# A change to a kernel

A Trainium2 kernel in raw Bass. Each change is traced through the code before it is run; then its result is given, and at the end why.

## The inputs

From the reference program:

~~~python
kernel_name = 'mk_adj_resnorm_d2_adj_r2_095f83'
~~~

The reference program's inputs, by name, type and shape:

~~~text
x: float32 [32, 256, 128]
adj: float32 [256, 256]
L0_gnn_W1: float32 [128, 128]
L0_gnn_b1: float32 [128]
L0_gnn_W2: float32 [128, 128]
L0_gnn_b2: float32 [128]
L1_gnn_Wg0: float32 [128, 128]
L1_gnn_bg0: float32 [128]
L1_gnn_Wg1: float32 [128, 128]
L1_gnn_bg1: float32 [128]
L1_gnn_Wih: float32 [4, 512, 128]
L1_gnn_Whh: float32 [4, 512, 128]
L1_gnn_bih: float32 [4, 512]
L1_gnn_bhh: float32 [4, 512]
~~~

## The kernel

This version passes the check below. Parts that the changes do not touch are left out, as marked.

~~~python
from contextlib import ExitStack
import concourse.bass as bass
from concourse import mybir
ALU = mybir.AluOpType
ACT = mybir.ActivationFunctionType
F32 = mybir.dt.float32
AX_X = mybir.AxisListType.X
P = 128
T = 2
N = T * P
LN_EPS = 1e-5
# ... lines 12 to 23 stand in the diff
        self.engine.wait_ge(self.sem, self.base + self.n)
def spectral_lstm_kernel(nc, x, adj, W1, b1, W2, b2, Wg0, bg0, Wg1, bg1, Wih, Whh, bih, bhh, out, DEBUG=None):
    B = x.shape[0]
    with ExitStack() as ctx:
        def sb(name, shape, dt=F32):
            return ctx.enter_context(nc.sbuf_tensor(name, shape, dt))
# ... lines 30 to 45 stand in the diff
        UT = sb("UT", [P, T, N])
        S = sb("S", [P, T, N])
        rowA = sb("rowA", [P, N])
        rowB = sb("rowB", [P, N])
        rowC = sb("rowC", [P, N])
# ... lines 51 to 83 stand in the diff
        rF = sb("rF", [P, T, N])
        rB = sb("rB", [P, T, N])
        Z = sb("Z", [P, T, N])
        ZT = sb("ZT", [P, T, N])
        lam = sb("lam", [P, T])
# ... lines 89 to 112 left out
        bias = sb("bias", [P, 16])
# ... lines 114 to 153 left out
        (x_loaded, w_loaded, gw_loaded, wT_ready, wT_saved, bias_ready, rsum_ready, rsum_saved, xst_ready, xT_ready,
# ... lines 155 to 157 left out
         x2_stats, x2_root, out_ready, y_used, fin_link, prod_ready) = [sem(n) for n in (
# ... lines 159 to 164 left out
        consts = sem("consts")
# ... lines 166 to 170 left out
        colsum_ready = sem("colsum_ready")
# ... lines 172 to 187 stand in the diff
        hh_link = sem("hh_link")
        diag_ready = sem("diag_ready")
        drow_ready = sem("drow_ready")
        ms_link = sem("ms_link")
        tw_link = sem("tw_link")
        vec_link = sem("vec_link")
        amax_ready = sem("amax_ready")
        alam_ready = sem("alam_ready")
# ... lines 196 to 203 left out
        gram_saved = sem("gram_saved")
# ... lines 205 to 217 stand in the diff
            sp.dma_start(adj_sb[:], adj.rearrange("(t p) n -> p t n", p=P)).then_inc(loaded_adj, 16)
# ... lines 219 to 222 left out
            for k in range(C):
                sp.dma_start(bg0_row[:, k, :], bg0.unsqueeze(0)).then_inc(w_loaded, 16)
            sp.dma_start(bg1_row[:], bg1.unsqueeze(0)).then_inc(w_loaded, 16)
# ... lines 226 to 240 left out
            if DEBUG:
# ... lines 242 to 247 left out
                sp.dma_start(o[:, 0, 1024:1280], d_row[:]).then_inc(stored, 16)
                sp.dma_start(o[:, 1, 1024:1280], e_row[:]).then_inc(stored, 16)
                sp.dma_start(o[:, 0, 1280:1282], lo[:]).then_inc(stored, 16)
                sp.wait_ge(stored, 16 * 7)
        @block.gpsimd
        def _(pool):
# ... lines 254 to 280 stand in the diff
                        nc.gpsimd.tensor_tensor(QT[:, t, :], QT[:, t, :], qtmp[:, t, :],
# ... lines 282 to 288 stand in the diff
                                     banks[4 + k % 4][:, :], ACT.Copy).then_inc(wT_saved, 1)
            act.wait_ge(rsum_ready, 2)
            nc.scalar.activation(bias[:], banks[3][:, 256:272], ACT.Copy).then_inc(rsum_saved, 1)
            for k in range(2):
# ... lines 293 to 309 stand in the diff
                    nc.scalar.activation(xst[:, t, :], xs[:, t, bass.ds(c * CW, CW)], ACT.Copy).then_inc(xst_ready, 1)
# ... lines 311 to 313 left out
                for t in range(T):
                    act.wait_ge(G_ready, c * T + t + 1)
                    nc.scalar.activation(G[:, t, bass.ds(c * CW, CW)], banks[3 + t][:, :],
                                         ACT.Copy).then_inc(G_saved, 1)
            act.wait_ge(Znorm_ready, 1)
            nc.scalar.activation(zr[:, 0:2], nsq[:], ACT.Sqrt).then_inc(Zroot_ready, 1)
            with act.Fori(0, CHUNKS) as c:
                for t in range(T):
                    act.wait_ge(aggb_ready, 1 + c * T + t + 1)
# ... lines 323 to 328 left out
            nc.scalar.activation(rsq[:], MV[:, :, :, 1], ACT.Sqrt, bias=eps_col[:, 0:1]).then_inc(x1_root, 1)
            with act.Fori(0, CHUNKS) as c:
# ... lines 331 to 345 left out
                for k, (wd, step, _, _, shape) in enumerate(JOBS):
                    act.wait_ge(gates_ready, c * NJ + k + 1)
                    for g_, fn in ((0, ACT.Sigmoid), (2, ACT.Tanh), (1, ACT.Sigmoid), (3, ACT.Sigmoid)):
                        if g_ == 1 and step == 0:
                            continue
                        nc.scalar.activation(shaped(gates[k % 2][:, g_, :], shape),
                                             shaped(banks[4 * (k % 2) + g_][:, :], shape), fn,
                                             bias=bias[:, 4 * (wd - 1) + g_:4 * (wd - 1) + g_ + 1]
# ... lines 354 to 357 left out
            act.wait_ge(x2_stats, 1)
# ... lines 359 to 365 stand in the diff
                    ins = nc.tensor.transpose(banks[t][:, s * P:(s + 1) * P], adj_sb[:, s, t * P:(t + 1) * P],
# ... lines 367 to 383 left out
            def over_rows(out_ap, lhs, rhs, t0):
                for t in range(t0, T):
                    ins = nc.tensor.matmul(out_ap, lhs(t), rhs(t), start=(t == t0), stop=(t == T - 1))
                return ins
# ... lines 388 to 390 left out
            for t in range(T):
                ins = nc.tensor.matmul(banks[3][0:1, 0:N], ones[:, 0:1], adjT[:, t, :], start=(t == 0),
                                       stop=(t == T - 1))
# ... lines 394 to 424 stand in the diff
                    pe.wait_ge(xst_ready, c * T + t + 1)
# ... lines 426 to 429 left out
                for t in range(T):
                    pe.wait_ge(xT_saved, c * T + t + 1)
                    if t == 0:
                        pe.wait_ge(G_saved, 1 + c * T)
                    for b in range(C):
                        ins = nc.tensor.matmul(banks[3 + t][:, b * P:(b + 1) * P], xT[:, t, b * P:(b + 1) * P],
# ... lines 436 to 443 stand in the diff
                    ins = nc.tensor.transpose(banks[t][:, s * P:(s + 1) * P], Z[:, s, t * P:(t + 1) * P], ident[:])
# ... lines 445 to 452 left out
            square(2, QT, ZT).then_inc(Uraw_ready, 1)
            square(3, ZT, QT).then_inc(Uraw_ready, 1)
# ... lines 455 to 460 left out
            with pe.Fori(0, CHUNKS) as c:
                pe.wait_ge(aggb_ready, 1 + c * T)
# ... lines 463 to 476 left out
                pe.wait_ge(y_used, 1 + c * T)
# ... lines 478 to 491 left out
            with pe.Fori(0, CHUNKS) as c:
# ... lines 493 to 510 left out
                pe.wait_ge(x2_ready, 1 + c * T)
# ... lines 512 to 542 left out
        @block.vector
# ... lines 544 to 551 stand in the diff
                V.tensor_copy(adjT[:, t, :], banks[t][:, 0:N]).then_inc(adjT_saved, 1)
# ... lines 553 to 556 left out
            V.tensor_tensor(msk[:], S[:], I_, ALU.mult).then_inc(S_ready, 1)
# ... lines 558 to 563 left out
            V.tensor_scalar(rowB[:], rowA[:], TINY, None, ALU.max).then_inc(deg_ready, 1)
# ... lines 565 to 570 left out
            link(V.tensor_scalar(rowB[:], rowA[:], 0.0, None, ALU.is_gt))
            link(V.tensor_tensor(rowD[:], rowD[:], rowB[:], ALU.mult))
            for t in range(T):
                link(V.tensor_tensor(wk[:, t, :], I_[:, t, :], rowD[:], ALU.mult))
# ... lines 575 to 639 stand in the diff
            link(V.tensor_scalar(e2s[:], e2s[:], FLOOR, -1.0, ALU.max, ALU.mult))
            link(V.tensor_scalar(e_row[:], NB[:], -1.0, None, ALU.mult))
# ... lines 642 to 644 left out
            link(V.tensor_scalar(rowA[:], d_row[:], -1.0, None, ALU.mult))
            link(V.tensor_tensor(rowA[:], rowA[:], d_row[:], ALU.max))
            link(V.tensor_tensor(rowB[:], e_row[:], NB[:], ALU.max))
            link(V.tensor_reduce(sm[:, 0:1], rowA[:], AX_X, ALU.max))
# ... lines 649 to 722 stand in the diff
                vec(V.tensor_scalar(msk[:, t, :], gam[:, t, :], moved[:, t:t + 1], None, ALU.is_le))
                vec(V.tensor_tensor_scan(out=wk[:, t, :], data0=msk[:, t, :], data1=msk[:, t, :], initial=0.0,
# ... lines 725 to 733 stand in the diff
                    vec(V.tensor_scalar(r_[:, t, :], r_[:, t, :], -3e38, 3e38, ALU.max, ALU.min))
                vec(V.tensor_tensor_scan(out=wk[:, t, ::-1], data0=rF[:, t, ::-1], data1=msk[:, t, ::-1],
                                         initial=0.0, op0=ALU.mult, op1=ALU.add))
                vec(V.tensor_tensor_scan(out=Z[:, t, :], data0=rB[:, t, :], data1=msk[:, t, :],
# ... lines 738 to 778 left out
            for side, eo, zo, do in ((1, -2, -2, -1), (2, 0, 1, 0)):
# ... lines 780 to 786 left out
                vec(V.scalar_tensor_tensor(out=jt[:, side], in0=jt[:, side], scalar=-1.0, in1=jt[:, side],
# ... lines 788 to 794 stand in the diff
            for side in (1, 2):
                vec(V.tensor_scalar(jt[:, side], jt[:, side], sm[:, 2:3], None, ALU.is_gt))
            vec(V.tensor_tensor(jt[:, 1], jt[:, 1], jt[:, 2], ALU.subtract))
# ... lines 798 to 831 left out
            def stats(chain, c):
                for t in range(T):
                    for b in range(C):
                        V.bn_stats(st6[:, t * C + b, :], xw[:, t, b * D:(b + 1) * D]).then_inc(chain.sem, 1)
                        chain.n += 1
                dve.wait_ge(chain.sem, chain.base + chain.n)
                for t in range(T):
                    V.tensor_scalar(xs[:, t, bass.ds(c * CW, CW)], xw[:, t, :], 1.0, None,
                                    ALU.mult).then_inc(chain.sem, 1)
                for i in range(T * C):
                    V.bn_aggr(mvc[:, i, :], st6[:, i, :]).then_inc(chain.sem, 1)
                chain.n += T + T * C
                dve.wait_ge(chain.sem, chain.base + chain.n)
# ... lines 845 to 849 left out
            with dve.Fori(0, CHUNKS) as c:
                net = Chain(dve, net_link, before + c * (T + STATS))
                for t in range(T):
                    dve.wait_ge(agg_ready, c * T + t + 1)
                    V.tensor_tensor(rl[:, t, :].rearrange("p (c d) -> p c d", c=C),
                                    banks[t][:, :].rearrange("p (c d) -> p c d", c=C), over_batches(b1_bc[:]),
                                    ALU.add).then_inc(aggb_ready, 1)
                for t in range(T):
                    dve.wait_ge(y_ready, c * T + t + 1)
                    here = xs[:, t, bass.ds(c * CW, CW)]
                    V.tensor_tensor(xw[:, t, :], here, banks[4 + t][:, :], ALU.add).then_inc(y_used, 1)
                    dve.wait_ge(y_used, 1 + c * T + t + 1)
# ... lines 862 to 864 left out
            V.tensor_copy(sm[:, 0:1], sm[:, 1:2]).then_inc(x1_stats, 1)
# ... lines 866 to 869 left out
            with dve.Fori(0, CHUNKS) as c:
# ... lines 871 to 899 left out
                for t in range(T):
                    dve.wait_ge(hT_ready, c * T + t + 1)
                    here = xs[:, t, bass.ds(c * CW, CW)]
                    V.tensor_tensor(xw[:, t, :], here, banks[4 + t][:, :], ALU.add).then_inc(x2_ready, 1)
                dve.wait_ge(x2_ready, 1 + (c + 1) * T)
                stats(fin, c)
                assert fin.n == FIN
            V.tensor_copy(sm[:, 0:1], sm[:, 1:2]).then_inc(x2_stats, 1)
            dve.wait_ge(x2_root, 1)
            V.reciprocal(rstd[:], rsq[:]).then_inc(x2_stats, 1)
# ... lines 910 to 934 left out
~~~

## The check

Each version is built for the chip and then run in the instruction-level simulator with its race detector on. The run must end, and the outputs must be finite and agree with the reference within bounds. A version can fail by a data race, a semaphore race, a deadlock, NaN or inf, wrong values, a read of memory that it has not written, or a refusal by the build. The simulator fills memory that was never written with NaN and refuses most reads of bytes that still belong to an earlier tile.

## Change 1, to the kernel above

~~~diff
--- before.py
+++ after.py
@@ -12,12 +12,17 @@
 TINY = 1e-30
 POINTS = 7
 ROUNDS = 9
-UNROLL = 15
+BIG = 1e38
 FLOOR = 1e-37
 DEFLATE = 8.0 * 2.0 ** -24
 class Chain:
     def __init__(self, engine, sem, base=0):
         self.engine, self.sem, self.base, self.n = engine, sem, base, 0
+    def post(self, ins):
+        self.n += 1
+        ins.then_inc(self.sem, 1)
+    def wait(self, n):
+        self.engine.wait_ge(self.sem, self.base + n)
     def __call__(self, ins):
         self.n += 1
         ins.then_inc(self.sem, 1)
@@ -30,16 +35,23 @@
         def sem(name):
             return ctx.enter_context(nc.semaphore(name))
         banks = [ctx.enter_context(nc.psum_tensor(f"bank{i}", [P, 512], F32)) for i in range(8)]
+        GR = 4
+        H = P // 2
         adj_sb = sb("adj_sb", [P, T, N])
         adjT = sb("adjT", [P, T, N])
         ident = sb("ident", [P, P])
         ones = sb("ones", [P, P])
         one_col = sb("one_col", [P, 1])
-        A_I = sb("A_I", [P, T, 2 * N])
-        mask_I = sb("mask_I", [P, T, 2 * N])
+        A = sb("A", [P, T, N + 1])
+        I_vec = sb("I_vec", [P, T, N + 1])
+        I_ = I_vec[:, :, 0:N]
+        vec_col = I_vec[:, :, N]
+        below = sb("below", [P, T, N + 1])
+        swap = sb("swap", [P, P])
+        pair = sb("pair", [P, P])
+        lower_half = sb("lower_half", [P, 1])
         QT = sb("QT", [P, T, N])
-        nodeidx = sb("nodeidx", [P, T])
-        tiny_col = sb("tiny_col", [P, 1])
+        eigidx = sb("eigidx", [P, GR])
         credit = sb("credit", [P, 6])
         eps_col = sb("eps_col", [P, 1])
         U = sb("U", [P, T, N])
@@ -51,33 +63,43 @@
         rowD = sb("rowD", [P, N])
         deg_col = sb("deg_col", [P, T])
         dinv_col = sb("dinv_col", [P, T])
-        ae = sb("ae", [P, T, 2])
-        sa = sb("sa", [P, 2])
+        sigma = sb("sigma", [P, 1])
         sgh = sb("sgh", [P, 1])
-        srt = sb("srt", [P, 1])
+        flag = sb("flag", [P, 1])
+        root = sb("root", [P, 1])
         sm = sb("sm", [P, 8])
         NB = sb("NB", [P, N])
-        v = sb("v", [P, T])
-        nrv = sb("nrv", [P, T])
+        junk = sb("junk", [P, T, N])
+        Aa = sb("Aa", [P, T])
+        p_col = sb("p_col", [P, T])
+        below_next = sb("below_next", [P, T])
+        parts = sb("parts", [P, 4, T])
+        base_col = sb("base_col", [P, T])
+        s2 = sb("s2", [P, 2, T])
         pv = sb("pv", [P, T])
-        px = sb("px", [P, T])
-        s2 = sb("s2", [P, T])
         qtmp = sb("qtmp", [P, T, N])
         d_row = sb("d_row", [P, N])
         e_row = sb("e_row", [P, N])
         e2s = sb("e2s", [P, N])
-        F = T * POINTS
+        F = GR * POINTS
         pts = sb("pts", [P, F])
-        dx = sb("dx", [P, N, F])
-        q = sb("q", [P, N, F])
-        rat = sb("rat", [P, max(F, 4)])
-        qc = sb("qc", [P, UNROLL, F])
+        dx = sb("dx", [P, H * 2, F])
+        q = sb("q", [P, H * 2, F])
+        inv = sb("inv", [P, F])
+        dd = sb("dd", [P, N])
+        e2d = sb("e2d", [P, N])
+        last = sb("last", [P, F])
+        gneg = sb("gneg", [P, F])
         frac = sb("frac", [P, POINTS])
         cnt = sb("cnt", [P, F])
-        lo = sb("lo", [P, T])
+        lo = sb("lo", [P, GR])
+        lamg = sb("lamg", [P, GR])
         width = sb("width", [P, 1])
-        moved = sb("moved", [P, T])
-        e2d = sb("e2d", [P, N, 2])
+        moved = sb("moved", [P, GR])
+        dx4 = dx[:].rearrange("p n f -> p (n f)")[:, 0:N * GR]
+        q4 = q[:].rearrange("p n f -> p (n f)")[:, 0:N * GR]
+        top = sb("top", [P, T, N])
+        bottom = sb("bottom", [P, T, N])
         gam = sb("gam", [P, T, N])
         msk = sb("msk", [P, T, N])
         wk = sb("wk", [P, T, N])
@@ -172,16 +194,21 @@
         deg_ready = sem("deg_ready")
         degroot_ready = sem("degroot_ready")
         L_ready = sem("L_ready")
-        col_ready = sem("col_ready")
-        norm_ready = sem("norm_ready")
+        a_ready = sem("a_ready")
+        arow_ready = sem("arow_ready")
         sigma_ready = sem("sigma_ready")
         root_ready = sem("root_ready")
         v_ready = sem("v_ready")
+        p_ready = sem("p_ready")
+        A_done = sem("A_done")
+        last_ready = sem("last_ready")
+        partner_ready = sem("partner_ready")
+        count_ready = sem("count_ready")
+        total_ready = sem("total_ready")
+        q_ready = sem("q_ready")
+        qswap_ready = sem("qswap_ready")
         nrv_ready = sem("nrv_ready")
         prow_ready = sem("prow_ready")
-        vrow_ready = sem("vrow_ready")
-        pv_ready = sem("pv_ready")
-        k_ready = sem("k_ready")
         qrow_ready = sem("qrow_ready")
         qtmp_ready = sem("qtmp_ready")
         QT_done = sem("QT_done")
@@ -205,13 +232,14 @@
         U_ready = sem("U_ready")
         U_saved = sem("U_saved")
         stored = sem("stored")
-        PHASES = [(0, P - 1, 0), (P - 1, N - 1, 1)]
-        HH = (19, 16)
-        MS_FIXED = 13
+        PHASES = [(k * 64, (k + 1) * 64, k * 64) for k in range(4)]
+        HH = (21, 18)
         def hh_before(j, t0):
-            return j * HH[0] if t0 == 0 else j * HH[1] + (P - 1) * (HH[0] - HH[1])
+            return j * HH[0] if t0 == 0 else j * HH[1] + P * (HH[0] - HH[1])
         def qtmp_before(j, t0):
-            return j * 2 if t0 == 0 else j + (P - 1)
+            return j * 2 if t0 == 0 else j + P
+        MS_LINKS = 2 * (P - 1) + 14
+        CONSTS = 8 + POINTS
         block = ctx.enter_context(nc.Block())
         @block.sync
         def _(sp):
@@ -254,27 +282,36 @@
             link = Chain(pool, pool_link)
             nc.gpsimd.memset(ones[:], 1.0).then_inc(consts, 1)
             nc.gpsimd.memset(one_col[:], 1.0).then_inc(consts, 1)
-            nc.gpsimd.memset(tiny_col[:], TINY).then_inc(consts, 1)
             nc.gpsimd.memset(eps_col[:], LN_EPS).then_inc(consts, 1)
             for k in range(POINTS):
                 nc.gpsimd.memset(frac[:, k:k + 1], (k + 1) / (POINTS + 1)).then_inc(consts, 1)
-            for i, ahead in enumerate((qrow_ready, qtmp_ready, G_saved, aggb_ready, y_used, x2_ready)):
+            for i, ahead in enumerate((A_done, qtmp_ready, G_saved, aggb_ready, y_used, x2_ready)):
                 nc.gpsimd.memset(credit[:, i:i + 1], 0.0).then_inc(ahead, 1)
             link(nc.gpsimd.memset(ident[:], 0.0))
             nc.gpsimd.affine_select(out=ident[:], in_=ident[:], compare_op=ALU.not_equal, fill=1.0, base=0,
                                     pattern=[[-1, P]], channel_multiplier=1).then_inc(consts, 1)
-            link(nc.gpsimd.memset(A_I[:, :, N:2 * N], 0.0))
-            nc.gpsimd.affine_select(out=A_I[:, :, N:2 * N], in_=A_I[:, :, N:2 * N], compare_op=ALU.not_equal,
-                                    fill=1.0, base=0, pattern=[[P, T], [-1, N]],
-                                    channel_multiplier=1).then_inc(consts, 1)
-            link(nc.gpsimd.memset(mask_I[:], 1.0))
-            nc.gpsimd.affine_select(out=mask_I[:, :, 0:N], in_=mask_I[:, :, 0:N], compare_op=ALU.is_gt,
-                                    fill=0.0, base=0, pattern=[[P, T], [-1, N]],
-                                    channel_multiplier=1).then_inc(consts, 1)
+            link(nc.gpsimd.memset(I_vec[:], 0.0))
+            nc.gpsimd.affine_select(out=I_, in_=I_, compare_op=ALU.not_equal, fill=1.0, base=0,
+                                    pattern=[[P, T], [-1, N]], channel_multiplier=1).then_inc(consts, 1)
+            link(nc.gpsimd.memset(below[:], 1.0))
+            nc.gpsimd.affine_select(out=below[:], in_=below[:], compare_op=ALU.is_gt, fill=0.0, base=0,
+                                    pattern=[[P, T], [-1, N + 1]], channel_multiplier=1).then_inc(consts, 1)
+            link(nc.gpsimd.memset(lower_half[:], 1.0))
+            nc.gpsimd.affine_select(out=lower_half[:], in_=lower_half[:], compare_op=ALU.is_gt, fill=0.0, base=H,
+                                    pattern=[[0, 1]], channel_multiplier=-1).then_inc(consts, 1)
+            link(nc.gpsimd.memset(swap[:], 0.0))
+            link(nc.gpsimd.affine_select(out=swap[:], in_=swap[:], compare_op=ALU.not_equal, fill=1.0, base=-H,
+                                         pattern=[[-1, P]], channel_multiplier=1))
+            link(nc.gpsimd.affine_select(out=swap[:], in_=swap[:], compare_op=ALU.not_equal, fill=1.0, base=H,
+                                         pattern=[[-1, P]], channel_multiplier=1))
+            link(nc.gpsimd.tensor_copy(pair[:], swap[:]))
+            nc.gpsimd.affine_select(out=pair[:], in_=pair[:], compare_op=ALU.not_equal, fill=1.0, base=0,
+                                    pattern=[[-1, P]], channel_multiplier=1).then_inc(consts, 1)
             link(nc.gpsimd.memset(QT[:], 0.0))
             nc.gpsimd.affine_select(out=QT[:], in_=QT[:], compare_op=ALU.not_equal, fill=1.0, base=0,
                                     pattern=[[P, T], [-1, N]], channel_multiplier=1).then_inc(QT_done, 1)
-            for j0, j1, t0 in PHASES:
+            for j0, j1, c0 in PHASES:
+                t0 = c0 // P
                 with pool.Fori(j0, j1) as j:
                     for t in range(t0, T):
                         pool.wait_ge(qtmp_ready, 1 + qtmp_before(j, t0) + t - t0 + 1)
@@ -282,7 +319,7 @@
                                                 ALU.add).then_inc(QT_done, 1)
         @block.scalar
         def _(act):
-            act.wait_ge(consts, 7 + POINTS)
+            act.wait_ge(consts, CONSTS)
             for k in range(8):
                 act.wait_ge(wT_ready, k + 1)
                 nc.scalar.activation(WT[k // 4][:, k % 4 * 4:k % 4 * 4 + 4, :].rearrange("p k d -> p (k d)"),
@@ -293,17 +330,18 @@
                 nc.scalar.activation(rsum_row[:, k, :], banks[3][0:1, 0:N], ACT.Copy).then_inc(rsum_saved, 1)
             act.wait_ge(deg_ready, 1)
             nc.scalar.activation(rowC[:], rowB[:], ACT.Sqrt).then_inc(degroot_ready, 1)
-            for j0, j1, t0 in PHASES:
+            for j0, j1, c0 in PHASES:
+                t0 = c0 // P
                 with act.Fori(j0, j1) as j:
-                    act.wait_ge(sigma_ready, j + 1)
-                    nc.scalar.activation(srt[:], banks[7][:, 0:1], ACT.Sqrt,
-                                         bias=tiny_col[:, 0:1]).then_inc(root_ready, 1)
-                    act.wait_ge(nrv_ready, j + 1)
-                    act.wait_ge(qrow_ready, 1 + j + 1)
+                    n = act.snap(j + 1)
+                    act.wait_ge(sigma_ready, n)
+                    nc.scalar.activation(root[:], sigma[:], ACT.Sqrt).then_inc(root_ready, 1)
+                    act.wait_ge(nrv_ready, n)
+                    act.wait_ge(qrow_ready, n)
                     act.wait_ge(QT_done, qtmp_before(j, t0) + 1)
                     for t in range(t0, T):
                         nc.scalar.activation(qtmp[:, t, :], banks[5][:, 0:N], ACT.Copy,
-                                             scale=nrv[:, t:t + 1]).then_inc(qtmp_ready, 1)
+                                             scale=parts[:, 0, t:t + 1]).then_inc(qtmp_ready, 1)
             act.wait_ge(x_loaded, 16 * T)
             with act.Fori(0, CHUNKS) as c:
                 for t in range(T):
@@ -359,7 +397,7 @@
             nc.scalar.activation(rsq[:], MV[:, :, :, 1], ACT.Sqrt, bias=eps_col[:, 0:1]).then_inc(x2_root, 1)
         @block.tensor
         def _(pe):
-            pe.wait_ge(consts, 7 + POINTS)
+            pe.wait_ge(consts, CONSTS)
             pe.wait_ge(loaded_adj, 16)
             for t in range(T):
                 for s in range(T):
@@ -394,31 +432,26 @@
             ins.then_inc(rsum_ready, 1)
             nc.tensor.transpose(banks[3][:, 256:272], bstage[:, 0, :], ident[0:16, 0:16]).then_inc(rsum_ready, 1)
             pe.wait_ge(rsum_saved, 3)
-            for j0, j1, t0 in PHASES:
-                c0, w = t0 * P, N - t0 * P
-                with pe.Fori(j0, j1) as j:
-                    pe.wait_ge(col_ready, j + 1)
-                    over_rows(banks[7][:, 0:1], lambda t: ae[:, t, 0:1].to_broadcast([P, P]),
-                              lambda t: ae[:, t, 0:1], t0).then_inc(sigma_ready, 1)
-                    over_rows(banks[0][:, 0:2], lambda t: ae[:, t, 0:1].to_broadcast([P, P]),
-                              lambda t: ae[:, t, :], t0).then_inc(norm_ready, 1)
-                    pe.wait_ge(v_ready, j + 1)
-                    for m in range(t0, T):
-                        over_rows(banks[1][:, m:m + 1], lambda t: A_I[:, t, m * P:(m + 1) * P],
-                                  lambda t: v[:, t:t + 1], t0)
-                    vb = lambda t: v[:, t:t + 1].to_broadcast([P, P])
-                    over_rows(banks[2][:, 0:w], vb, lambda t: A_I[:, t, c0:N], t0).then_inc(prow_ready, 1)
-                    over_rows(banks[3][:, 0:w], vb, lambda t: A_I[:, t, N + c0:2 * N], t0).then_inc(vrow_ready, 1)
-                    pe.wait_ge(pv_ready, j + 1)
-                    nc.tensor.matmul(banks[4][:, 0:T - t0], ones[:], pv[:, t0:T], start=True,
-                                     stop=True).then_inc(k_ready, 1)
-                    pe.wait_ge(QT_done, qtmp_before(j, t0) + 1)
-                    over_rows(banks[5][:, 0:N], vb, lambda t: QT[:, t, :], t0).then_inc(qrow_ready, 1)
+            for j0, j1, c0 in PHASES:
+                t0, w = c0 // P, N - c0
+                with pe.Fori(j0 // 2, j1 // 2) as half_j:
+                    for odd in range(2):
+                        n = pe.snap(half_j * 2 + (odd + 1))
+                        j = half_j * 2 + odd
+                        pe.wait_ge(a_ready, n)
+                        over_rows(banks[odd][:, 0:w + 1], lambda t: I_vec[:, t, N:N + 1].to_broadcast([P, P]),
+                                  lambda t: I_vec[:, t, c0:N + 1], t0).then_inc(arow_ready, 1)
+                        pe.wait_ge(p_ready, n)
+                        over_rows(banks[2][:, 0:w + 1], lambda t: p_col[:, t:t + 1].to_broadcast([P, P]),
+                                  lambda t: I_vec[:, t, c0:N + 1], t0).then_inc(prow_ready, 1)
+                        pe.wait_ge(QT_done, qtmp_before(j, t0) + 1)
+                        over_rows(banks[5][:, 0:N], lambda t: I_vec[:, t, N:N + 1].to_broadcast([P, P]),
+                                  lambda t: QT[:, t, :], t0).then_inc(qrow_ready, 1)
             pe.wait_ge(diag_ready, 1)
             for t in range(T):
                 ins = nc.tensor.matmul(banks[0][:, 0:N], ones[:], msk[:, t, :], start=(t == 0), stop=(t == T - 1))
             ins.then_inc(drow_ready, 1)
-            pe.wait_ge(QT_done, qtmp_before(N - 1, 1) + 1)
+            pe.wait_ge(QT_done, qtmp_before(N, 1) + 1)
             pe.wait_ge(w_loaded, 16 * (7 + C))
             with pe.Fori(0, CHUNKS) as c:
                 for t in range(T):
@@ -436,8 +469,18 @@
                                                W1s[:], start=True, stop=True)
                     ins.then_inc(G_ready, 1)
             pe.wait_ge(G_saved, 1 + CHUNKS * T)
+            with pe.Fori(0, ROUNDS) as r:
+                n = pe.snap(r + 1)
+                pe.wait_ge(last_ready, n)
+                nc.tensor.matmul(banks[6][:, 0:F], swap[:], last[:], start=True, stop=True).then_inc(partner_ready, 1)
+                pe.wait_ge(count_ready, n)
+                nc.tensor.matmul(banks[7][:, 0:F], pair[:], cnt[:], start=True, stop=True).then_inc(total_ready, 1)
+            pe.wait_ge(q_ready, 1)
+            for k in range(2):
+                nc.tensor.matmul(banks[6 + k][:, :], swap[:], q4[:, k * 512:(k + 1) * 512], start=True,
+                                 stop=True).then_inc(qswap_ready, 1)
             pe.wait_ge(amax_ready, 2)
-            nc.tensor.matmul(banks[6][:, 0:2], ones[:], pv[:, 0:2], start=True, stop=True).then_inc(alam_ready, 1)
+            nc.tensor.matmul(banks[0][:, 0:2], ones[:], pv[:, 0:2], start=True, stop=True).then_inc(alam_ready, 1)
             pe.wait_ge(Z_ready, T)
             for t in range(T):
                 for s in range(T):
@@ -544,8 +587,7 @@
         def _(dve):
             V = nc.vector
             link = Chain(dve, dve_link)
-            I_ = A_I[:, :, N:2 * N]
-            dve.wait_ge(consts, 7 + POINTS)
+            dve.wait_ge(consts, CONSTS)
             dve.wait_ge(loaded_adj, 16)
             for t in range(T):
                 dve.wait_ge(adjT_ready, t + 1)
@@ -575,65 +617,95 @@
                 link(V.tensor_reduce(dinv_col[:, t:t + 1], wk[:, t, :], AX_X, ALU.add))
                 link(V.tensor_tensor(wk[:, t, :], I_[:, t, :], rowA[:], ALU.mult))
                 link(V.tensor_tensor(wk[:, t, :], wk[:, t, :], S[:, t, :], ALU.subtract))
-                link(V.scalar_tensor_tensor(out=A_I[:, t, 0:N], in0=wk[:, t, :], scalar=dinv_col[:, t:t + 1],
+                link(V.scalar_tensor_tensor(out=A[:, t, 0:N], in0=wk[:, t, :], scalar=dinv_col[:, t:t + 1],
                                             in1=rowD[:], op0=ALU.mult, op1=ALU.mult))
-                link(V.tensor_reduce(nodeidx[:, t:t + 1], mask_I[:, t, 0:N], AX_X, ALU.add))
-            for j0, j1, t0 in PHASES:
-                c0, w = t0 * P, N - t0 * P
+            link(V.tensor_reduce(sm[:, 0:1], below[:, 0, 0:N], AX_X, ALU.add))
+            link(V.tensor_scalar(sm[:, 1:2], lower_half[:], -1.0, float(H), ALU.add, ALU.mult))
+            for g in range(GR):
+                link(V.tensor_scalar(eigidx[:, g:g + 1], sm[:, 0:1], sm[:, 1:2], float(g * H), ALU.add, ALU.add))
+            link(V.memset(A[:, :, N:N + 1], 0.0))
+            V.tensor_tensor(vec_col, A[:, :, 0], below[:, :, 0], ALU.mult).then_inc(a_ready, 1)
+            for j0, j1, c0 in PHASES:
+                t0, w = c0 // P, N - c0
                 ts = slice(t0, T)
-                with dve.Fori(j0, j1) as j:
-                    hh = Chain(dve, hh_link, hh_before(j, t0))
-                    nb = NB[:, bass.ds(j, 1)]
-                    V.tensor_tensor(ae[:, ts, :], A_I[:, ts, bass.ds(j, 2, N + 1)],
-                                    mask_I[:, ts, bass.ds(j, 2, N + 1)], ALU.mult).then_inc(col_ready, 1)
-                    dve.wait_ge(norm_ready, j + 1)
-                    hh(V.tensor_copy(sa[:], banks[0][:, 0:2]))
-                    hh(V.tensor_scalar(sgh[:], sa[:, 1:2], 0.0, -0.5, ALU.is_ge, ALU.add))
-                    dve.wait_ge(root_ready, j + 1)
-                    hh(V.reciprocal(sm[:, 0:1], srt[:]))
-                    hh(V.scalar_tensor_tensor(out=sm[:, 0:1], in0=sm[:, 0:1], scalar=sa[:, 0:1], in1=srt[:],
-                                              op0=ALU.mult, op1=ALU.add))
-                    hh(V.tensor_tensor(nb, sm[:, 0:1], sgh[:], ALU.mult))
-                    dve.wait_ge(qrow_ready, 1 + j)
-                    V.scalar_tensor_tensor(out=v[:, ts], in0=ae[:, ts, 1], scalar=nb, in1=ae[:, ts, 0],
-                                           op0=ALU.mult, op1=ALU.add).then_inc(v_ready, 1)
-                    hh(V.scalar_tensor_tensor(out=sm[:, 1:2], in0=sa[:, 1:2], scalar=nb, in1=sa[:, 0:1],
-                                              op0=ALU.mult, op1=ALU.add))
-                    hh(V.tensor_scalar(sm[:, 1:2], sm[:, 1:2], TINY, None, ALU.max))
-                    hh(V.reciprocal(sm[:, 2:3], sm[:, 1:2]))
-                    hh(V.tensor_scalar(sm[:, 3:4], sm[:, 2:3], -1.0, None, ALU.mult))
-                    V.tensor_tensor(sm[:, 4:5], sm[:, 2:3], sm[:, 2:3], ALU.mult).then_inc(hh_link, 1)
-                    hh.n += 1
-                    dve.wait_ge(v_ready, j + 1)
-                    dve.wait_ge(qtmp_ready, 1 + qtmp_before(j, t0))
-                    V.tensor_scalar(nrv[:, ts], v[:, ts], sm[:, 3:4], None, ALU.mult).then_inc(nrv_ready, 1)
-                    dve.wait_ge(prow_ready, j + 1)
-                    V.tensor_tensor(pv[:, ts], banks[1][:, ts], v[:, ts], ALU.mult).then_inc(pv_ready, 1)
-                    hh(V.tensor_scalar(px[:, ts], banks[1][:, ts], sm[:, 3:4], None, ALU.mult))
-                    dve.wait_ge(nrv_ready, j + 1)
-                    for t in range(t0, T):
-                        V.scalar_tensor_tensor(out=A_I[:, t, c0:N], in0=banks[2][:, 0:w],
-                                               scalar=nrv[:, t:t + 1], in1=A_I[:, t, c0:N],
-                                               op0=ALU.mult, op1=ALU.add).then_inc(hh_link, 1)
-                    hh.n += T - t0
-                    dve.wait_ge(k_ready, j + 1)
-                    if t0 == 0:
-                        hh(V.tensor_copy(sm[:, 6:8], banks[4][:, 0:2]))
-                        hh(V.tensor_tensor(sm[:, 6:7], sm[:, 6:7], sm[:, 7:8], ALU.add))
-                    else:
-                        hh(V.tensor_copy(sm[:, 6:7], banks[4][:, 0:1]))
-                    hh(V.tensor_tensor(sm[:, 5:6], sm[:, 6:7], sm[:, 4:5], ALU.mult))
-                    hh(V.scalar_tensor_tensor(out=s2[:, ts], in0=v[:, ts], scalar=sm[:, 5:6], in1=px[:, ts],
-                                              op0=ALU.mult, op1=ALU.add))
-                    dve.wait_ge(vrow_ready, j + 1)
-                    for t in range(t0, T):
-                        V.scalar_tensor_tensor(out=A_I[:, t, c0:N], in0=banks[3][:, 0:w],
-                                               scalar=s2[:, t:t + 1], in1=A_I[:, t, c0:N],
-                                               op0=ALU.mult, op1=ALU.add).then_inc(hh_link, 1)
-                    hh.n += T - t0
-                    dve.wait_ge(hh_link, hh.base + hh.n)
-                    assert hh.n == HH[t0]
-            V.tensor_tensor(msk[:], A_I[:, :, 0:N], I_, ALU.mult).then_inc(diag_ready, 1)
+                with dve.Fori(j0 // 2, j1 // 2) as half_j:
+                    for odd in range(2):
+                        j = half_j * 2 + odd
+                        n = dve.snap(j + 1)
+                        hh = Chain(dve, hh_link, hh_before(j, t0))
+                        arow = banks[odd]
+                        prow = banks[2]
+                        nb = NB[:, bass.ds(j, 1)]
+                        lead = bass.ds(j + 1 - c0, 1)
+                        nextc = bass.ds(j + 1, 1)
+                        col = lambda m: m[:, ts, nextc].squeeze(2)
+                        dve.wait_ge(arow_ready, n)
+                        V.tensor_scalar(sigma[:], arow[:, w:w + 1], TINY, None, ALU.max).then_inc(sigma_ready, 1)
+                        hh.post(V.tensor_scalar(sgh[:], arow[:, lead], 0.0, -0.5, ALU.is_ge, ALU.add))
+                        dve.wait_ge(sigma_ready, n)
+                        hh.post(V.tensor_scalar(flag[:], sigma[:], TINY, None, ALU.is_gt))
+                        dve.wait_ge(A_done, n)
+                        for t in range(t0, T):
+                            hh.post(V.tensor_tensor_reduce(out=junk[:, t, 0:w], in0=A[:, t, c0:N], in1=arow[:, 0:w],
+                                                           scale=1.0, scalar=0.0, op0=ALU.mult, op1=ALU.add,
+                                                           accum_out=Aa[:, t:t + 1]))
+                        hh.wait(2)
+                        hh.post(V.tensor_tensor(sgh[:], sgh[:], flag[:], ALU.mult))
+                        dve.wait_ge(root_ready, n)
+                        hh(V.reciprocal(sm[:, 0:1], root[:]))
+                        hh(V.scalar_tensor_tensor(out=sm[:, 1:2], in0=sm[:, 0:1], scalar=sigma[:, 0:1], in1=root[:],
+                                                  op0=ALU.mult, op1=ALU.add))
+                        hh(V.tensor_tensor(nb, sm[:, 1:2], sgh[:], ALU.mult))
+                        V.scalar_tensor_tensor(out=vec_col[:, ts], in0=col(I_vec), scalar=nb, in1=vec_col[:, ts],
+                                               op0=ALU.mult, op1=ALU.add).then_inc(v_ready, 1)
+                        V.scalar_tensor_tensor(out=p_col[:, ts], in0=col(A), scalar=nb, in1=Aa[:, ts],
+                                               op0=ALU.mult, op1=ALU.add).then_inc(p_ready, 1)
+                        hh.post(V.scalar_tensor_tensor(out=sm[:, 2:3], in0=arow[:, lead], scalar=nb, in1=sigma[:],
+                                                       op0=ALU.mult, op1=ALU.add))
+                        at_h = hh.n
+                        hh.post(V.tensor_tensor(base_col[:, ts], col(A), col(below), ALU.mult))
+                        hh.wait(at_h)
+                        hh.post(V.reciprocal(sm[:, 3:4], sm[:, 2:3]))
+                        at_rh = hh.n
+                        hh.post(V.tensor_scalar(arow[:, lead], arow[:, lead], nb, None, ALU.add))
+                        hh.wait(at_rh)
+                        hh(V.tensor_scalar(sm[:, 4:5], sm[:, 3:4], flag[:, 0:1], -1.0, ALU.mult, ALU.mult))
+                        minus_rh = sm[:, 4:5]
+                        dve.wait_ge(p_ready, n)
+                        dve.wait_ge(qtmp_ready, 1 + qtmp_before(j, t0))
+                        V.tensor_scalar(parts[:, 0, ts], vec_col[:, ts], minus_rh, None, ALU.mult).then_inc(nrv_ready, 1)
+                        hh(V.tensor_scalar(parts[:, 1, ts], p_col[:, ts], minus_rh, None, ALU.mult))
+                        hh.post(V.tensor_tensor(parts[:, 2:4, ts], parts[:, 0:2, ts],
+                                                col(below).unsqueeze(1).to_broadcast([P, 2, T - t0]), ALU.mult))
+                        at_parts = hh.n
+                        dve.wait_ge(prow_ready, n)
+                        hh.post(V.tensor_tensor(sm[:, 5:6], prow[:, w:w + 1], minus_rh, ALU.mult))
+                        at_g = hh.n
+                        hh.wait(at_parts)
+                        hh.post(V.scalar_tensor_tensor(out=base_col[:, ts], in0=parts[:, 2, ts], scalar=prow[:, lead],
+                                                       in1=base_col[:, ts], op0=ALU.mult, op1=ALU.add))
+                        hh.wait(at_g)
+                        hh(V.scalar_tensor_tensor(out=s2[:, :, ts], in0=parts[:, 0::2, ts], scalar=sm[:, 5:6],
+                                                  in1=parts[:, 1::2, ts], op0=ALU.mult, op1=ALU.add))
+                        dve.wait_ge(qrow_ready, n)
+                        V.scalar_tensor_tensor(out=vec_col[:, ts], in0=s2[:, 1, ts], scalar=arow[:, lead],
+                                               in1=base_col[:, ts], op0=ALU.mult, op1=ALU.add).then_inc(a_ready, 1)
+                        first = hh.n
+                        for t in range(t0, T):
+                            hh.post(V.scalar_tensor_tensor(out=A[:, t, c0:N], in0=prow[:, 0:w],
+                                                           scalar=parts[:, 0, t:t + 1], in1=A[:, t, c0:N],
+                                                           op0=ALU.mult, op1=ALU.add))
+                        for t in range(t0, T):
+                            hh.wait(first + 1 + t - t0)
+                            ins = V.scalar_tensor_tensor(out=A[:, t, c0:N], in0=arow[:, 0:w],
+                                                         scalar=s2[:, 0, t:t + 1], in1=A[:, t, c0:N],
+                                                         op0=ALU.mult, op1=ALU.add)
+                            if t < T - 1:
+                                hh.post(ins)
+                        ins.then_inc(A_done, 1)
+                        assert hh.n == HH[t0], (t0, hh.n)
+            dve.wait_ge(A_done, 1 + N)
+            V.tensor_tensor(msk[:], A[:, :, 0:N], I_, ALU.mult).then_inc(diag_ready, 1)
             link(V.memset(NB[:, N - 1:N], 0.0))
             link(V.memset(e2s[:, 0:1], 0.0))
             link(V.tensor_tensor(e2s[:, 1:N], NB[:, 0:N - 1], NB[:, 0:N - 1], ALU.mult))
@@ -649,74 +721,80 @@
             link(V.tensor_reduce(sm[:, 1:2], rowB[:], AX_X, ALU.max))
             link(V.tensor_scalar(sm[:, 2:3], sm[:, 1:2], 2.0, sm[:, 0:1], ALU.mult, ALU.add))
             link(V.tensor_scalar(width[:], sm[:, 2:3], 2.002, None, ALU.mult))
-            for t in range(T):
-                link(V.tensor_scalar(lo[:, t:t + 1], width[:], -0.5, None, ALU.mult))
-            chunk_links = 2 * UNROLL + 1
-            chunks = (N - 1) // UNROLL
-            round_links = MS_FIXED + chunk_links * chunks
+            for g in range(GR):
+                link(V.tensor_scalar(lo[:, g:g + 1], width[:], -0.5, None, ALU.mult))
+            link(V.memset(dd[:, 0:1], 0.0))
+            link(V.memset(e2d[:, 0:1], 0.0))
+            link(V.tensor_copy(dd[0:H, :], d_row[0:H, :]))
+            link(V.tensor_copy(dd[H:P, :], d_row[H:P, ::-1]))
+            link(V.tensor_copy(e2d[0:H, 1:N], e2s[0:H, 1:N]))
+            link(V.tensor_copy(e2d[H:P, 1:N], e2s[H:P, N - 1:0:-1]))
+            def pivots(chain, steps, shifted, pivot, width_):
+                for i in range(1, steps):
+                    chain(V.reciprocal(inv[:, 0:width_], pivot(i - 1)))
+                    chain(V.scalar_tensor_tensor(out=pivot(i), in0=inv[:, 0:width_], scalar=e2d[:, i:i + 1],
+                                                 in1=shifted(i), op0=ALU.mult, op1=ALU.add))
             with dve.Fori(0, ROUNDS) as r:
-                ms = Chain(dve, ms_link, r * round_links)
-                for t in range(T):
-                    ms(V.tensor_scalar(pts[:, t * POINTS:(t + 1) * POINTS], frac[:], width[:, 0:1],
-                                       lo[:, t:t + 1], ALU.mult, ALU.add))
-                ms(V.tensor_tensor(dx[:], d_row[:].unsqueeze(2).to_broadcast([P, N, F]),
-                                   pts[:].unsqueeze(1).to_broadcast([P, N, F]), ALU.subtract))
-                ms(V.tensor_copy(qc[:, UNROLL - 1, :], dx[:, 0, :]))
-                V.tensor_copy(q[:, 0, :], dx[:, 0, :]).then_inc(ms_link, 1)
-                ms.n += 1
-                with dve.Fori(0, (N - 1) // UNROLL) as g:
-                    i0 = g * UNROLL
-                    st = Chain(dve, ms_link, r * round_links + ms.n + g * chunk_links)
-                    for u in range(UNROLL):
-                        st(V.reciprocal(rat[:, 0:F], qc[:, (u - 1) % UNROLL, :]))
-                        st(V.scalar_tensor_tensor(out=qc[:, u, :], in0=rat[:, 0:F],
-                                                  scalar=e2s[:, bass.ds(i0 + u + 1, 1)],
-                                                  in1=dx[:, bass.ds(i0 + u + 1, 1), :].squeeze(1),
-                                                  op0=ALU.mult, op1=ALU.add))
-                    st(V.tensor_copy(q[:, bass.ds(i0 + 1, UNROLL), :], qc[:]))
-                ms.base = r * round_links + chunk_links * chunks
-                ms(V.tensor_scalar(q[:], q[:], 0.0, None, ALU.is_lt))
+                n = dve.snap(r + 1)
+                ms = Chain(dve, ms_link, r * MS_LINKS)
+                ms(V.scalar_tensor_tensor(out=pts[:].rearrange("p (g f) -> p g f", g=GR),
+                                          in0=frac[:].unsqueeze(1).to_broadcast([P, GR, POINTS]),
+                                          scalar=width[:, 0:1], in1=lo[:].unsqueeze(2).to_broadcast([P, GR, POINTS]),
+                                          op0=ALU.mult, op1=ALU.add))
+                ms(V.tensor_tensor(dx[:], dd[:, 0:P].unsqueeze(2).to_broadcast([P, P, F]),
+                                   pts[:].unsqueeze(1).to_broadcast([P, P, F]), ALU.subtract))
+                ms(V.tensor_copy(q[:, 0, :], dx[:, 0, :]))
+                pivots(ms, P, lambda i: dx[:, i, :], lambda i: q[:, i, :], F)
+                V.tensor_scalar(last[:], q[:, P - 1, :], -BIG, BIG, ALU.max, ALU.min).then_inc(last_ready, 1)
+                dve.wait_ge(last_ready, n)
+                ms.post(V.tensor_scalar(q[:], q[:], 0.0, None, ALU.is_lt))
+                ms.post(V.tensor_scalar(gneg[:], last[:], 0.0, None, ALU.is_lt))
+                ms.wait(ms.n - 1)
                 ms(V.tensor_reduce(cnt[:], q[:].rearrange("p n f -> p f n"), AX_X, ALU.add))
-                for t in range(T):
-                    c = cnt[:, t * POINTS:(t + 1) * POINTS]
-                    ms(V.tensor_scalar(c, c, nodeidx[:, t:t + 1], None, ALU.is_le))
-                    ms(V.tensor_reduce(moved[:, t:t + 1], c, AX_X, ALU.add))
+                dve.wait_ge(partner_ready, n)
+                ms(V.reciprocal(inv[:], banks[6][:, 0:F]))
+                ms(V.scalar_tensor_tensor(out=inv[:], in0=inv[:], scalar=e2s[:, P:P + 1], in1=last[:],
+                                          op0=ALU.mult, op1=ALU.add))
+                ms(V.tensor_scalar(inv[:], inv[:], 0.0, None, ALU.is_lt))
+                ms(V.tensor_tensor(inv[:], inv[:], gneg[:], ALU.subtract))
+                V.scalar_tensor_tensor(out=cnt[:], in0=inv[:], scalar=lower_half[:, 0:1], in1=cnt[:],
+                                       op0=ALU.mult, op1=ALU.add).then_inc(count_ready, 1)
                 ms(V.tensor_scalar(width[:], width[:], 1.0 / (POINTS + 1), None, ALU.mult))
+                dve.wait_ge(total_ready, n)
+                ms(V.tensor_tensor(inv[:].rearrange("p (g f) -> p g f", g=GR),
+                                   banks[7][:, 0:F].rearrange("p (g f) -> p g f", g=GR),
+                                   eigidx[:].unsqueeze(2).to_broadcast([P, GR, POINTS]), ALU.is_le))
+                ms(V.tensor_reduce(moved[:], inv[:].rearrange("p (g f) -> p g f", g=GR), AX_X, ALU.add))
                 ms(V.scalar_tensor_tensor(out=lo[:], in0=moved[:], scalar=width[:, 0:1], in1=lo[:],
                                           op0=ALU.mult, op1=ALU.add))
-                assert ms.n == MS_FIXED, ms.n
+                assert ms.n == MS_LINKS, ms.n
             link(V.tensor_scalar(width[:], width[:], 0.5, None, ALU.mult))
-            link(V.tensor_scalar(lam[:], lo[:], width[:, 0:1], None, ALU.add))
+            link(V.tensor_scalar(lamg[:], lo[:], width[:, 0:1], None, ALU.add))
+            link(V.tensor_copy(lam[0:H, :], lamg[0:H, 0:T]))
+            link(V.tensor_copy(lam[H:P, :], lamg[H:P, T:GR]))
             V.tensor_tensor(pv[:, 0:1], lam[:, 0:1], I_[:, 0, 0:1], ALU.mult).then_inc(amax_ready, 1)
             V.tensor_tensor(pv[:, 1:2], lam[:, 1:2], I_[:, 1, N - 1:N], ALU.mult).then_inc(amax_ready, 1)
-            lam_b = lam[:].unsqueeze(1).to_broadcast([P, N, T])
-            link(V.tensor_tensor(dx[:, :, 0:T], d_row[:].unsqueeze(2).to_broadcast([P, N, T]), lam_b, ALU.subtract))
-            link(V.tensor_tensor(dx[:, :, T:2 * T], d_row[:, ::-1].unsqueeze(2).to_broadcast([P, N, T]), lam_b,
-                                 ALU.subtract))
-            link(V.tensor_copy(e2d[:, :, 0], e2s[:]))
-            link(V.memset(e2d[:, 0:1, 1], 0.0))
-            link(V.tensor_copy(e2d[:, 1:N, 1], e2s[:, N - 1:0:-1]))
-            link(V.tensor_copy(q[:, 0, 0:2 * T], dx[:, 0, 0:2 * T]))
-            link(V.tensor_copy(qc[:, UNROLL - 1, 0:2 * T], dx[:, 0, 0:2 * T]))
-            with dve.Fori(0, (N - 1) // UNROLL) as g:
-                i0 = g * UNROLL
-                st = Chain(dve, tw_link, g * (3 * UNROLL + 1))
-                for u in range(UNROLL):
-                    st(V.reciprocal(rat[:, 0:2 * T], qc[:, (u - 1) % UNROLL, 0:2 * T]))
-                    for way in range(2):
-                        c = slice(way * T, (way + 1) * T)
-                        V.scalar_tensor_tensor(out=qc[:, u, c], in0=rat[:, c],
-                                               scalar=e2d[:, bass.ds(i0 + u + 1, 1), way],
-                                               in1=dx[:, bass.ds(i0 + u + 1, 1), c].squeeze(1),
-                                               op0=ALU.mult, op1=ALU.add).then_inc(tw_link, 1)
-                    st.n += 2
-                    dve.wait_ge(tw_link, st.base + st.n)
-                st(V.tensor_copy(q[:, bass.ds(i0 + 1, UNROLL), 0:2 * T], qc[:, :, 0:2 * T]))
+            link(V.tensor_tensor(dx4.rearrange("p (n g) -> p n g", g=GR), dd[:].unsqueeze(2).to_broadcast([P, N, GR]),
+                                 lamg[:].unsqueeze(1).to_broadcast([P, N, GR]), ALU.subtract))
+            link(V.tensor_copy(q4[:, 0:GR], dx4[:, 0:GR]))
+            tw = Chain(dve, tw_link)
+            pivots(tw, N, lambda i: dx4[:, i * GR:(i + 1) * GR], lambda i: q4[:, i * GR:(i + 1) * GR], GR)
+            V.tensor_scalar(q4, q4, -BIG, BIG, ALU.max, ALU.min).then_inc(q_ready, 1)
+            dve.wait_ge(q_ready, 1)
+            own = q4.rearrange("p (n g) -> p g n", g=GR)
+            tw(V.tensor_copy(top[0:H], own[0:H, 0:T, :]))
+            tw(V.tensor_copy(bottom[H:P], own[H:P, T:GR, ::-1]))
+            dve.wait_ge(qswap_ready, 2)
+            for k in range(2):
+                other = banks[6 + k][:, :].rearrange("p (n g) -> p g n", g=GR)
+                tw(V.tensor_copy(bottom[0:H, :, N - (k + 1) * P:N - k * P], other[0:H, 0:T, ::-1]))
+                tw(V.tensor_copy(top[H:P, :, k * P:(k + 1) * P], other[H:P, T:GR, :]))
             vec = Chain(dve, vec_link)
             for t in range(T):
-                top, bottom, base = q[:, :, t], q[:, ::-1, T + t], dx[:, :, t]
-                vec(V.tensor_tensor(gam[:, t, :], top, bottom, ALU.add))
-                vec(V.tensor_tensor(gam[:, t, :], gam[:, t, :], base, ALU.subtract))
+                down, up = top[:, t, :], bottom[:, t, :]
+                vec(V.tensor_tensor(gam[:, t, :], down, up, ALU.add))
+                vec(V.tensor_scalar(wk[:, t, :], d_row[:], lam[:, t:t + 1], None, ALU.subtract))
+                vec(V.tensor_tensor(gam[:, t, :], gam[:, t, :], wk[:, t, :], ALU.subtract))
                 vec(V.scalar_tensor_tensor(out=gam[:, t, :], in0=gam[:, t, :], scalar=-1.0, in1=gam[:, t, :],
                                            op0=ALU.mult, op1=ALU.max))
                 vec(V.tensor_reduce(moved[:, t:t + 1], gam[:, t, :], AX_X, ALU.min))
@@ -725,9 +803,9 @@
                                          op0=ALU.add, op1=ALU.bypass))
                 vec(V.tensor_scalar(wk[:, t, :], wk[:, t, :], 1.0, None, ALU.is_equal))
                 vec(V.tensor_tensor(msk[:, t, :], msk[:, t, :], wk[:, t, :], ALU.mult))
-                vec(V.reciprocal(rF[:, t, :], top))
+                vec(V.reciprocal(rF[:, t, :], down))
                 vec(V.tensor_tensor(rF[:, t, :], rF[:, t, :], NB[:], ALU.mult))
-                vec(V.reciprocal(rB[:, t, :], bottom))
+                vec(V.reciprocal(rB[:, t, :], up))
                 vec(V.memset(rB[:, t, 0:1], 0.0))
                 vec(V.tensor_tensor(rB[:, t, 1:N], rB[:, t, 1:N], NB[:, 0:N - 1], ALU.mult))
                 for r_ in (rF, rB):
@@ -788,7 +866,7 @@
                                            op0=ALU.mult, op1=ALU.max))
                 vec(V.tensor_scalar(jt[:, side], jt[:, side], 2.0 ** 0.5, None, ALU.mult))
             dve.wait_ge(alam_ready, 1)
-            vec(V.tensor_copy(sm[:, 0:2], banks[6][:, 0:2]))
+            vec(V.tensor_copy(sm[:, 0:2], banks[0][:, 0:2]))
             vec(V.scalar_tensor_tensor(out=sm[:, 0:2], in0=sm[:, 0:2], scalar=-1.0, in1=sm[:, 0:2],
                                        op0=ALU.mult, op1=ALU.max))
             vec(V.tensor_scalar(sm[:, 2:3], sm[:, 0:1], sm[:, 1:2], DEFLATE, ALU.max, ALU.mult))
~~~

### Trace

1. Hunks in order.
   - Constants: `UNROLL` goes, `BIG` comes, and `Chain` gains `post` and `wait`.
   - Buffers: `A`, `I_vec`, `below` are [P,2,257]; `swap`, `pair`, `lower_half`, `eigidx` are new; `F` is 28; `dx` and `q` are [P,128,28]; `junk`, `parts`, `top`, `bottom`, `dd`, `e2d` are added or reshaped.
   - Semaphores: ten new, five gone. `PHASES` has four 64-step phases, with `HH = (21, 18)`, `MS_LINKS` and `CONSTS`.
   - GpSimd: new masks, and a credit on `A_done` instead of `qrow_ready`.
   - ScalarE: `root` from `sigma`, `qtmp` scaled by `parts[:, 0]`.
   - TensorE: arow in bank 0/1, prow in bank 2, qrow in bank 5, bisection in banks 6/7, swaps in 6/7, alam moved to bank 0.
   - VectorE: new reduction, two-ended Sturm count and pivots, gamma from `top` and `bottom`.

2. Constants. Increments of `consts` are ones, one_col, eps (3), frac (7), ident, `I_`, `below`, `lower_half`, `pair`: 15. `CONSTS = 8 + POINTS` is 15. `swap` has no increment of its own, but the linked copy into `pair` follows its linked writes. `lower_half` keeps 1 while 64 - p > 0. The two selects on `swap` fill p = i+64 and p = i-64. These agree.

3. Does the `hh` count match? For t0=0: sgh 1, flag 2, two reductions 4, sgh*flag 5, reciprocal, sum, nb 8, h 9, base 10, reciprocal 11, lead 12, minus_rh 13, parts1 14, masked parts 15, g 16, base 17, s2 18, two A updates 20, one posted second update 21. For t0=1, one reduction, one first update and one second update drop: 18. The base at j=128 is 128*18 + 128*3 = 2688 = 128*21.

4. Other counts. At j=0 `dve.wait_ge(A_done, n)` asks 1, met by the credit; at j=1 it asks 2, met only after j=0's last A update. The end asks 257 = 1+256. `QT_done` ends at 1+256+128 = 385, and `qtmp_before(N, 1) + 1` is 385. With its credit gone, ScalarE waits `qrow_ready >= n`, so 1 at j=0 and 256 at the end. Consistent.

5. Is bank 0/1 rewritten too early? j+2 reuses bank `odd` after `a_ready` j+3, posted late in trip j+1. Trip j+1 first waited `A_done` j+2, so both A updates of trip j had read the row. The write into `arow[:, lead]` comes after `hh.wait(at_h)`, and its readers follow a full link. Bank 2 is rewritten only after `p_ready` of the next trip, also behind `A_done`. Bank 5 is rewritten after the previous QT adds, which imply that ScalarE's reads are done.

6. `vec_col` holds a, then v, then next a. v is written after `arow_ready`. Nobody waits on `v_ready`, so does qrow see v? TensorE waits `p_ready`, attached to the next VectorE instruction; the Trainium skill gives VectorE a strict FIFO queue, and p follows v there. Next a is written after `dve.wait_ge(qrow_ready, n)`, the last TensorE read of v; matmuls complete in program order. `p_col` is rewritten one trip later, after `prow_ready`. `parts[:, 0]` is rewritten only after `qtmp_ready`, and `root` only after the next `sigma_ready`.

7. Arithmetic. 2h = v·v, `s2[:, 0]` = v(p·v)/h² - p/h, and A gains -v p/h + s2 v. The next column is masked A column + parts2*prow[lead] + s2[1]*v_lead, the same column early. At j=63, lead is 64 with w=256; at j=64, c0=64, lead 1, w=192. At j=127 nextc is 128, lead 64.

8. Last trip j=255: nextc=256 is inside 257 columns, lead 64 = w. a is zero there, since `below` column 255 has no row above it. sigma is TINY, flag 0, nb 0, h = TINY, 1/h = 1e30, times flag gives 0. `A` column 256 was set to 0. Nothing is unwritten and nothing is infinite.

9. Bisection count: pts, dx, copy (3), 127*2 = 254, giving 257; then q, gneg, cnt, four on inv, width, inv, moved, lo: 268. `MS_LINKS` = 254+14 = 268. `last` and `cnt` are rewritten only after `partner_ready` and `total_ready` of the former round. Bank 6 and bank 7 are rewritten after `last_ready` and `count_ready`, behind VectorE's reads.

10. Signs: `e2s[:, 128]` couples nodes 127 and 128. The correction adds neg(a - e²/b) - neg(a) on p<64 only, and `pair` sums both halves. `eigidx` is p+64g on p<64 and p-64+64g above. `last` and `q4` are clamped to 1e38 before the matmul, so no 0*inf arises. Reciprocals of a zero pivot give inf inside the recursion; `e2s` is floored off zero, so the next product is not inf*0.

11. Pivots: 1024 columns of `q4` fit 3584. Swap halves are 512 columns each, one bank. Reversed placement for k=0 fills 128:256, and for k=1 fills 0:128. lam at p=127, t=1 is index 255, so both amax picks hold. The order of the other eigenvalues over (p,t) changes; the printed uses do not need sorted rows.

12. Bank 0 for alam: TensorE writes it after `G_saved` and `amax_ready`, then waits `Z_ready >= T` before transposing Z into bank 0. Is VectorE's copy out of bank 0 earlier than the last `Z_ready`? The increment lies in lines left out. The jt correction reads Z and seems to feed Z, which would place it afterwards; it cannot be confirmed. The old bank 6 would now collide with the swap reads, so the move itself is consistent.

13. Legality: each VectorE instruction has at most one PSUM tensor input; the PSUM write is fp32; 193 or 257 matmul columns fit a bank. Partition slices start at 0 or 64 on both sides. GpSimd touches no PSUM. Growth in SBUF is a few KiB; the total cannot be formed. The Trainium skill does not say how `tensor_tensor_reduce` is built.

14. Weighing: no printed line leads to a fault. The riskiest new access is next a over v in `vec_col`, closed by `dve.wait_ge(qrow_ready, n)`. Remaining doubts are bank 0 against the unseen `Z_ready`, and unseen uses of reshaped buffers. The forecast is a pass.

Verdict before the run: it passes the check (chance of passing: 73 in 100).

### Result

The version passed the check.

## Why change 1 passed

A near version failed with a data race:

~~~text
RaceCondition: Single-core race (core 0)
WRITE(q) without proper synchronization with prior op READ(q) which is DVE instruction #7228, but this WRITE is only synchronized with DVE instructions through #7227.
Prior Instruction I-3001 : DVE TensorScalarPtr wait:S[ms_link]>=R[DVE_tmp_2998] out=[dt.float32@last_set:[[28, 128], [1, 28]]] in=[dt.float32@q_set+3556:[[3584, 128], [1, 28]], -100000000000000000000000000000000000000, 100000000000000000000000000000000000000] op0=AluOpType.max reverse0=False op1=AluOpType.min reverse1=False apply_transpose=False is_tensor_scalar_addr=False is_scalar_tensor_tensor=False is_tensor_tensor_scan=False negate_second_output=False  update:S[last_ready]++1
[cut]
~~~

From that version to this one:

~~~diff
--- before.py
+++ after.py
@@ -747,6 +747,6 @@
                 pivots(ms, P, lambda i: dx[:, i, :], lambda i: q[:, i, :], F)
                 V.tensor_scalar(last[:], q[:, P - 1, :], -BIG, BIG, ALU.max, ALU.min).then_inc(last_ready, 1)
+                dve.wait_ge(last_ready, n)
                 ms.post(V.tensor_scalar(q[:], q[:], 0.0, None, ALU.is_lt))
-                dve.wait_ge(last_ready, n)
                 ms.post(V.tensor_scalar(gneg[:], last[:], 0.0, None, ALU.is_lt))
                 ms.wait(ms.n - 1)
~~~

The riskiest spot is just after the pivot recursion in each bisection round on VectorE. `V.tensor_scalar(last[:], q[:, P - 1, :], -BIG, BIG, ALU.max, ALU.min)` reads the last pivot row, and the next instruction overwrites all of `q` in place: `ms.post(V.tensor_scalar(q[:], q[:], 0.0, None, ALU.is_lt))`. The read increments `last_ready`, not `ms_link`, and nothing between it and the overwrite increments `ms_link`, so no `ms_link` wait ahead of the overwrite can cover it. `dve.wait_ge(last_ready, n)`, now ahead of the overwrite, does, with n = r + 1 against one increment a round.

The near version had that wait one line lower, after the overwrite. Its message names the pair. The prior READ is the TensorScalarPtr whose input is `q_set+3556`, 127 * 28 = 3556, row P - 1 with F = 28. It has `update:S[last_ready]++1`. The write was ordered only through #7227, the read being #7228.

The rule comes from the message: the checker asks for proper synchronization even between neighbouring VectorE instructions when the second overwrites what the first reads. The moved wait still stands before `gneg`, which reads `last`. In both versions `ms.wait(ms.n - 1)` stands later and orders `is_lt` on `q` before the `cnt` reduction.

The skill pages measure a stale same-engine read after a write, not a write after a read; the near version on a chip is not run.

The trace in hindsight. The forecast was right, but no step examined the deciding pair. Step 9 counts 257 + 11 = 268 links correctly and checks the later rewriting of `last`, yet not the in-place overwrite of `q` behind the read for `last`.

Step 13: "193 or 257 matmul columns" is incomplete. With w = 256, 192, 128 and 64, w + 1 is 257, 193, 129 or 65; all fit a bank.

Step 6 closes "does qrow see v?" on a strict FIFO queue, which gives issue order. The cited page does not state completion order. The checker accepted it; the chip is not run.

Step 12 rested on left-out lines for `Z_ready`. The run reported no race there. The open doubts on `tensor_tensor_reduce` building and the SBUF total are settled by the pass.

To carry over. When a VectorE instruction increments its own semaphore instead of the chain's, check that a wait that covers it (for instance on that semaphore or on the increment of a later VectorE instruction), or an explicit drain, stands before the next instruction that overwrites what it read, not only before the first reader of its result.
